# A change to a kernel

A Trainium2 kernel in Tile. Each change is traced through the code before it is run; then its result is given, and at the end why.

## The inputs

The reference program's inputs, by name, type and shape:

~~~text
L0_attn_hidden_states: float32 [8, 256, 256]
L0_attn_Wq: float32 [256, 256]
L0_attn_Wk: float32 [64, 256]
L0_attn_Wv: float32 [64, 256]
L0_attn_Wo: float32 [256, 256]
L0_ffn_gate_w: float32 [16, 256]
L0_ffn_expert_bias: float32 [16]
L0_ffn_w1: float32 [16, 256, 176]
L0_ffn_w2: float32 [16, 176, 256]
L0_ffn_w3: float32 [16, 256, 176]
L0_ffn_sw1: float32 [256, 352]
L0_ffn_sw2: float32 [352, 256]
L0_ffn_sw3: float32 [256, 352]
L0_c: float32 [8, 256]
L0_wmod: float32 [256, 1536]
~~~

## The kernel

This version passes the check below.

~~~python
import math
from contextlib import ExitStack
import concourse.bass as bass
import concourse.tile as tile
from concourse import mybir
from concourse.masks import make_identity
from concourse._compat import with_exitstack
F32 = mybir.dt.float32
AF = mybir.ActivationFunctionType
ALU = mybir.AluOpType
AX = mybir.AxisListType
PSUM = bass.MemoryType.PSUM
P = 128
B, S, HID = 8, 256, 256
NT = S // P
NK = HID // P
H, KV, D = 8, 2, 32
REP = H // KV
NH = H + 2 * KV
SW = 64
SCALAR = 256.0
QK_EPS = 1e-6
LN_EPS = 1e-5
SOFTCAP = 30.0
SIG_MIN = -87.0
E, INTER, NSH = 16, 176, 2
TOPK, G, TOPK_G = 4, 4, 2
EG = E // G
NE = E + NSH
FF = NE * INTER
NFC = (FF + P - 1) // P
GRP = 4
NGRP = (NFC + GRP - 1) // GRP
@with_exitstack
def kernel_body(
    ctx: ExitStack,
    tc: tile.TileContext,
    x_in: bass.AP,
    wqkvT: bass.AP,
    woT: bass.AP,
    gate_wT: bass.AP,
    expert_bias: bass.AP,
    w1: bass.AP,
    w2: bass.AP,
    w3: bass.AP,
    sw1: bass.AP,
    sw2: bass.AP,
    sw3: bass.AP,
    c_in: bass.AP,
    wmod: bass.AP,
    rope: bass.AP,
    out: bass.AP,
):
    nc = tc.nc
    const = ctx.enter_context(tc.tile_pool(name="const", bufs=1))
    keep = ctx.enter_context(tc.tile_pool(name="keep", bufs=B))
    c_sb = const.tile([B, HID], F32)
    nc.sync.dma_start(out=c_sb, in_=c_in)
    xs = []
    for b in range(B):
        xs.append(keep.tile([P, NT, HID], F32, tag="x", name=f"x_{b}"))
    def load_x(b):
        nc.sync.dma_start(out=xs[b], in_=x_in[b].rearrange("(t p) d -> p t d", p=P))
    load_x(0)
    mctx = ctx.enter_context(ExitStack())
    mp = mctx.enter_context(tc.tile_pool(name="modw", bufs=1))
    mps = mctx.enter_context(tc.tile_pool(name="modps", bufs=2, space=PSUM))
    wmod_sb = mp.tile([P, NK, 6 * HID], F32)
    nc.sync.dma_start(out=wmod_sb, in_=wmod.rearrange("(k p) n -> p k n", p=P))
    wqkv_sb = const.tile([P, NK, NH * D], F32)
    nc.sync.dma_start(out=wqkv_sb, in_=wqkvT.rearrange("(k p) n -> p k n", p=P))
    rope_sb = const.tile([P, NT, 2, D], F32)
    nc.sync.dma_start(out=rope_sb, in_=rope.rearrange("(t p) a d -> p t a d", p=P))
    load_x(1)
    wo_sb = const.tile([P, NK, HID], F32)
    nc.sync.dma_start(out=wo_sb, in_=woT.rearrange("(k p) n -> p k n", p=P))
    gw_sb = const.tile([P, NK, E], F32)
    nc.sync.dma_start(out=gw_sb, in_=gate_wT.rearrange("(k p) n -> p k n", p=P))
    bias_sb = const.tile([P, E], F32)
    nc.sync.dma_start(
        out=bias_sb,
        in_=expert_bias.rearrange("(o e) -> o e", o=1).to_broadcast([P, E]),
    )
    for b in range(2, B):
        load_x(b)
    w13_sb = const.tile([P, NK, NE, 2 * INTER], F32)
    w2_sb = const.tile([P, NFC, HID], F32)
    for e0 in range(0, E, EG):
        for half, w in enumerate((w1, w3)):
            for k in range(NK):
                nc.sync.dma_start(
                    out=w13_sb[:, k, e0 : e0 + EG, half * INTER : (half + 1) * INTER],
                    in_=w[e0 : e0 + EG, k * P : (k + 1) * P, :].rearrange("e p h -> p e h"),
                )
    for half, w in enumerate((sw1, sw3)):
        for k in range(NK):
            nc.sync.dma_start(
                out=w13_sb[:, k, E:NE, half * INTER : (half + 1) * INTER],
                in_=w[k * P : (k + 1) * P, :].rearrange("p (s h) -> p s h", s=NSH),
            )
    n_routed = E * INTER // P
    n_shared = NSH * INTER // P
    tail = NSH * INTER - n_shared * P
    w2_rows = w2.rearrange("e h d -> (e h) d")
    for c0 in range(0, n_routed, n_routed // 2):
        c1 = c0 + n_routed // 2
        nc.sync.dma_start(
            out=w2_sb[:, c0:c1, :],
            in_=w2_rows[c0 * P : c1 * P, :].rearrange("(c p) d -> p c d", p=P),
        )
    nc.sync.dma_start(
        out=w2_sb[:, n_routed : n_routed + n_shared, :],
        in_=sw2[0 : n_shared * P, :].rearrange("(c p) d -> p c d", p=P),
    )
    nc.sync.dma_start(out=w2_sb[:tail, NFC - 1, :], in_=sw2[n_shared * P :, :])
    ident = const.tile([P, P], F32)
    make_identity(nc, ident)
    nhalf = const.tile([P, NT * NH], F32)
    nc.gpsimd.memset(nhalf, -0.5)
    cap = const.tile([P, S + P], F32)
    nc.gpsimd.memset(cap, 1.0)
    nc.gpsimd.affine_select(
        out=cap[:, 0:S], in_=cap[:, 0:S], compare_op=ALU.is_ge, fill=-1.0,
        base=0, pattern=[[1, S]], channel_multiplier=-1,
    )
    nc.gpsimd.affine_select(
        out=cap[:, 0:S], in_=cap[:, 0:S], compare_op=ALU.is_ge, fill=-1.0,
        base=SW - 1, pattern=[[-1, S]], channel_multiplier=1,
    )
    nc.gpsimd.tensor_copy(cap[:, S : S + P], cap[:, 0:P])
    pmask = const.tile([P, P], F32)
    nc.gpsimd.memset(pmask, -1.0)
    nc.scalar.activation(pmask, pmask, AF.Exp, scale=SOFTCAP)
    lowG = const.tile([P, G, G], F32)
    lowE = const.tile([P, E, E], F32)
    for low, n in ((lowG, G), (lowE, E)):
        nc.gpsimd.memset(low, 1.0)
        nc.gpsimd.affine_select(
            out=low, in_=low, compare_op=ALU.is_gt, fill=0.0,
            base=0, pattern=[[1, n], [-1, n]], channel_multiplier=0,
        )
    pick = const.tile([B, B, P], F32)
    nc.vector.tensor_copy(pick, ident[0:B, 0:B].unsqueeze(2).to_broadcast([B, B, P]))
    gates = const.tile([B, 2, HID], F32)
    modT = const.tile([P, 4, NK, B], F32)
    mod_sb = mp.tile([B, 6, HID], F32)
    sig = mp.tile([B, HID], F32)
    nc.vector.tensor_scalar(sig, c_sb, SIG_MIN, None, ALU.max)
    nc.scalar.activation(sig, sig, AF.Exp, scale=-1.0)
    nc.vector.tensor_scalar(sig, sig, 1.0, None, ALU.add)
    nc.vector.reciprocal(sig, sig)
    sc = mp.tile([B, HID], F32)
    nc.vector.tensor_tensor(sc, c_sb, sig, ALU.mult)
    pt = mps.tile([P, NK, B], F32, tag="pt", name="scT_ps")
    for k in range(NK):
        nc.tensor.transpose(pt[:, k, :], sc[:, k * P : (k + 1) * P], ident[:B, :B])
    scT = mp.tile([P, NK, B], F32)
    nc.vector.tensor_copy(scT, pt)
    mod_flat = mod_sb.rearrange("p a d -> p (a d)")
    for n in range(3):
        pm = mps.tile([B, 512], F32, tag="pm", name=f"mod_ps_{n}")
        for k in range(NK):
            nc.tensor.matmul(
                out=pm,
                lhsT=scT[:, k, :],
                rhs=wmod_sb[:, k, n * 512 : (n + 1) * 512],
                start=(k == 0),
                stop=(k == NK - 1),
            )
        nc.vector.tensor_copy(mod_flat[:, n * 512 : (n + 1) * 512], pm)
    for a in (1, 4):
        nc.vector.tensor_scalar(mod_sb[:, a, :], mod_sb[:, a, :], 1.0, None, ALU.add)
    pt2 = mps.tile([P, 4, NK, B], F32, tag="pt", name="modT_ps")
    for i, a in enumerate((0, 1, 3, 4)):
        for k in range(NK):
            nc.tensor.transpose(
                pt2[:, i, k, :], mod_sb[:, a, k * P : (k + 1) * P], ident[:B, :B]
            )
    nc.vector.tensor_copy(modT, pt2)
    for i, a in enumerate((2, 5)):
        g = mod_sb[:, a, :]
        sgn = mp.tile([B, HID], F32, tag="sgn", name=f"sgn_{i}")
        nc.vector.tensor_scalar(sgn, g, 0.0, 2.0, ALU.is_ge, ALU.mult)
        mag = mp.tile([B, HID], F32, tag="mag", name=f"mag_{i}")
        nc.vector.scalar_tensor_tensor(mag, g, -1.0, g, ALU.mult, ALU.max)
        nc.vector.tensor_scalar(mag, mag, 0.25, None, ALU.max)
        nc.vector.scalar_tensor_tensor(gates[:, i, :], sgn, -1.0, mag, ALU.add, ALU.mult)
    mctx.close()
    gbs, h2Ts, cws = [], [], []
    with ExitStack() as actx:
        wk = actx.enter_context(tc.tile_pool(name="wk", bufs=2))
        prob = actx.enter_context(tc.tile_pool(name="prob", bufs=3))
        ps_m = actx.enter_context(tc.tile_pool(name="ps_m", bufs=2, space=PSUM))
        ps_s = actx.enter_context(tc.tile_pool(name="ps_s", bufs=2, space=PSUM))
        ps_o = actx.enter_context(tc.tile_pool(name="ps_o", bufs=1, space=PSUM))
        def misc(name):
            return ps_m.tile([P, 512], F32, tag="mm", name=name)
        def layernorm(src, name):
            st = wk.tile([P, NT, 6], F32, tag="ln_st", name=f"st_{name}")
            mv = wk.tile([P, NT, 2], F32, tag="ln_mv", name=f"mv_{name}")
            for t in range(NT):
                nc.vector.bn_stats(st[:, t, :], src[:, t, :])
                nc.vector.bn_aggr(mv[:, t, :], st[:, t, :])
            rs = wk.tile([P, NT, 1], F32, tag="ln_rs", name=f"rs_{name}")
            nc.vector.tensor_scalar(rs, mv[:, :, 1:2], LN_EPS, None, ALU.add)
            nc.gpsimd.tensor_tensor(rs[:, :, 0], rs[:, :, 0], nhalf[:, 0:NT], ALU.pow)
            xn = wk.tile([P, NT, HID], F32, tag="xn", name=f"xn_{name}")
            for t in range(NT):
                nc.vector.tensor_scalar(
                    xn[:, t, :], src[:, t, :], mv[:, t, 0:1], rs[:, t, :],
                    ALU.subtract, ALU.mult,
                )
            return xn
        def transposed(src, name):
            pt = misc(f"pt_{name}").rearrange("p (k s) -> p k s", k=NK)
            for k in range(NK):
                for t in range(NT):
                    nc.tensor.transpose(
                        pt[:, k, t * P : (t + 1) * P], src[:, t, k * P : (k + 1) * P], ident
                    )
            return pt
        def modulate(dst, pt, i, b):
            nc.vector.tensor_scalar(
                dst[:, 0, :], pt[:, 0, :], modT[:, i + 1, 0, b : b + 1],
                modT[:, i, 0, b : b + 1], ALU.mult, ALU.add,
            )
            nc.scalar.activation(
                dst[:, 1, :], pt[:, 1, :], AF.Identity,
                bias=modT[:, i, 1, b : b + 1], scale=modT[:, i + 1, 1, b : b + 1],
            )
        st1, st2, st3 = {}, {}, {}
        def qkv_stage(b):
            xn = layernorm(xs[b], f"a{b}")
            pt = transposed(xn, f"a{b}")
            hT = wk.tile([P, NK, S], F32, tag="hT", name=f"hT_{b}")
            modulate(hT, pt, 0, b)
            raw = wk.tile([P, NT, H + KV, D], F32, tag="raw", name=f"raw_{b}")
            r = wk.tile([P, NT, NH, D], F32, tag="r", name=f"r_{b}")
            for t in range(NT):
                pq = misc(f"pq_{b}_{t}")
                for k in range(NK):
                    nc.tensor.matmul(
                        out=pq[:, 0 : NH * D],
                        lhsT=hT[:, k, t * P : (t + 1) * P],
                        rhs=wqkv_sb[:, k, :],
                        start=(k == 0),
                        stop=(k == NK - 1),
                    )
                pqh = pq[:, 0 : NH * D].rearrange("p (h d) -> p h d", d=D)
                nc.scalar.copy(raw[:, t], pqh[:, 0 : H + KV, :])
                nc.scalar.copy(r[:, t, H + KV : NH, :], pqh[:, H + KV : NH, :])
            rot = wk.tile([P, NT, H + KV, D], F32, tag="scr", name=f"rot_{b}")
            hd = D // 2
            for t in range(NT):
                shape = [P, H + KV, D]
                nc.gpsimd.tensor_tensor(
                    r[:, t, 0 : H + KV, :], raw[:, t],
                    rope_sb[:, t, 0, :].unsqueeze(1).to_broadcast(shape), ALU.mult,
                )
            for lo, hi in ((0, hd), (hd, 0)):
                nc.vector.tensor_tensor(
                    rot[:, :, :, lo : lo + hd], raw[:, :, :, hi : hi + hd],
                    rope_sb[:, :, 1, lo : lo + hd].unsqueeze(2)
                    .to_broadcast([P, NT, H + KV, hd]),
                    ALU.mult,
                )
            nc.vector.tensor_tensor(
                r[:, :, 0 : H + KV, :], r[:, :, 0 : H + KV, :], rot, ALU.add
            )
            rf = r.rearrange("p t h d -> p (t h) d")
            n = NT * NH
            mean = wk.tile([P, n], F32, tag="mean", name=f"mean_{b}")
            nc.vector.tensor_reduce(mean, rf, AX.X, ALU.add)
            nc.vector.tensor_scalar(mean, mean, 1.0 / D, None, ALU.mult)
            nc.vector.tensor_tensor(
                rf, rf, mean.unsqueeze(2).to_broadcast([P, n, D]), ALU.subtract
            )
            sq = wk.tile([P, n, D], F32, tag="scr", name=f"sq_{b}")
            nc.scalar.activation(sq, rf, AF.Square)
            rstd = wk.tile([P, NT, NH], F32, tag="rstd", name=f"rstd_{b}")
            rstdf = rstd.rearrange("p t h -> p (t h)")
            nc.vector.tensor_reduce(rstdf, sq, AX.X, ALU.add)
            nc.vector.tensor_scalar(rstdf, rstdf, 1.0 / D, QK_EPS, ALU.mult, ALU.add)
            nc.gpsimd.tensor_tensor(rstdf, rstdf, nhalf, ALU.pow)
            qn = wk.tile([P, NT, H, D], F32, tag="qn", name=f"qn_{b}")
            nc.vector.tensor_tensor(
                qn, r[:, :, 0:H, :],
                rstd[:, :, 0:H].unsqueeze(3).to_broadcast([P, NT, H, D]), ALU.mult,
            )
            kn = wk.tile([P, NT, KV, REP, D], F32, tag="kn", name=f"kn_{b}")
            for t in range(NT):
                shape = [P, KV, REP, D]
                nc.gpsimd.tensor_tensor(
                    kn[:, t],
                    r[:, t, H : H + KV, :].unsqueeze(2).to_broadcast(shape),
                    rstd[:, t, H : H + KV].unsqueeze(2).unsqueeze(3).to_broadcast(shape),
                    ALU.mult,
                )
            va = wk.tile([P, NT, KV, D + 1], F32, tag="va", name=f"va_{b}", bufs=3)
            nc.gpsimd.memset(va[:, :, :, D : D + 1], 1.0)
            nc.vector.tensor_tensor(
                va[:, :, :, 0:D], r[:, :, H + KV : NH, :],
                rstd[:, :, H + KV : NH].unsqueeze(3).to_broadcast([P, NT, KV, D]), ALU.mult,
            )
            st1[b] = (qn, kn, va)
        def qk_transpose_stage(b):
            qn, kn, va = st1.pop(b)
            qT = wk.tile([P, NK, S], F32, tag="qT", name=f"qT_{b}")
            kT = wk.tile([P, KV, S], F32, tag="kT", name=f"kT_{b}")
            pt = transposed(qn.rearrange("p t h d -> p t (h d)"), f"q{b}")
            nc.scalar.copy(qT, pt)
            pt = transposed(kn.rearrange("p t g r d -> p t (g r d)"), f"k{b}")
            nc.vector.tensor_copy(kT, pt)
            st2[b] = (qT, kT, va)
        def attention_stage(b):
            qT, kT, va = st2.pop(b)
            at = wk.tile([P, NT, H, D], F32, tag="at", name=f"at_{b}")
            scale = SCALAR / math.sqrt(D) / SOFTCAP
            probs, sums = {}, {}
            def scores(pr):
                c = 2 * pr // REP
                ps = ps_s.tile([P, 2, 512], F32, tag="sc", name=f"sc_{b}_{pr}")
                for j in range(2):
                    r0 = ((2 * pr + j) % REP) * D
                    rows = slice(r0, r0 + D)
                    nc.tensor.matmul(
                        out=ps[:, j, 0:S], lhsT=kT[rows, c, 0:P], rhs=qT[rows, c, :],
                        start=True, stop=True,
                    )
                    nc.tensor.matmul(
                        out=ps[:, j, S : S + P], lhsT=kT[rows, c, P:S], rhs=qT[rows, c, P:S],
                        start=True, stop=True,
                    )
                th = prob.tile([P, 2, S + P], F32, tag="th", name=f"th_{b}_{pr}")
                nc.scalar.activation(th, ps[:, :, 0 : S + P], AF.Tanh, scale=scale)
                nc.vector.tensor_tensor(
                    th, th, cap.unsqueeze(1).to_broadcast([P, 2, S + P]), ALU.min
                )
                nc.scalar.activation(th, th, AF.Exp, scale=SOFTCAP)
                probs[pr] = th
            def values(pr):
                pe = probs.pop(pr)
                c = 2 * pr // REP
                pv = ps_o.tile([D + 1, 2, S], F32, tag="pv", name=f"pv_{b}_{pr}")
                nc.tensor.matmul(
                    out=pv, lhsT=va[:, 0, c, :], rhs=pe[:, :, 0:S], start=True, stop=False
                )
                nc.tensor.matmul(
                    out=pv[:, :, P:S], lhsT=va[:, 1, c, :], rhs=pe[:, :, S : S + P],
                    start=False, stop=False,
                )
                nc.tensor.matmul(
                    out=pv[:, :, 0:P], lhsT=va[:, 1, c, :],
                    rhs=pmask.unsqueeze(1).to_broadcast([P, 2, P]),
                    start=False, stop=True,
                )
                vs = prob.tile([D + 1, 2, S], F32, tag="vs", name=f"vs_{b}_{pr}", bufs=2)
                nc.scalar.copy(vs, pv)
                sums[pr] = vs
            def normalise(pr):
                vs = sums.pop(pr)
                po = ps_o.tile([P, NT, 2, 64], F32, tag="po", name=f"po_{b}_{pr}")
                for t in range(NT):
                    for j in range(2):
                        nc.tensor.transpose(
                            po[:, t, j, 0 : D + 1], vs[:, j, t * P : (t + 1) * P],
                            ident[: D + 1, : D + 1],
                        )
                rec = wk.tile([P, NT, 2], F32, tag="rec", name=f"rec_{b}_{pr}")
                nc.vector.reciprocal(rec, po[:, :, :, D])
                nc.vector.tensor_tensor(
                    at[:, :, 2 * pr : 2 * pr + 2, :], po[:, :, :, 0:D],
                    rec.unsqueeze(3).to_broadcast([P, NT, 2, D]), ALU.mult,
                )
            npr = H // 2
            for pr in range(npr + 2):
                if pr < npr:
                    scores(pr)
                if 0 <= pr - 1 < npr:
                    values(pr - 1)
                if pr >= 2:
                    normalise(pr - 2)
            st3[b] = at
        def project_stage(b):
            at = st3.pop(b)
            pg = misc(f"pg_{b}")
            nc.tensor.matmul(
                out=pg, lhsT=pick[:, b, :], rhs=gates.rearrange("p a d -> p (a d)"),
                start=True, stop=True,
            )
            ga = wk.tile([P, HID], F32, tag="ga", name=f"ga_{b}")
            gb = keep.tile([P, HID], F32, tag="gb", name=f"gb_{b}")
            nc.scalar.copy(ga, pg[:, 0:HID])
            nc.scalar.copy(gb, pg[:, HID : 2 * HID])
            pt = transposed(at.rearrange("p t h d -> p t (h d)"), f"o{b}")
            aT = wk.tile([P, NK, S], F32, tag="aT", name=f"aT_{b}")
            nc.scalar.copy(aT, pt)
            pw = misc(f"pw_{b}").rearrange("p (t d) -> p t d", t=NT)
            for t in range(NT):
                for k in range(NK):
                    nc.tensor.matmul(
                        out=pw[:, t, :], lhsT=aT[:, k, t * P : (t + 1) * P], rhs=wo_sb[:, k, :],
                        start=(k == 0), stop=(k == NK - 1),
                    )
            ao = wk.tile([P, NT, HID], F32, tag="ao", name=f"ao_{b}", bufs=1)
            nc.vector.tensor_tensor(
                ao, pw, ga.unsqueeze(1).to_broadcast([P, NT, HID]), ALU.mult
            )
            nc.gpsimd.tensor_tensor(xs[b], xs[b], ao, ALU.add)
            gbs.append(gb)
            st3[b] = layernorm(xs[b], f"f{b}")
        def route_stage(b):
            pt = transposed(st3.pop(b), f"f{b}")
            h2T = keep.tile([P, NK, S], F32, tag="h2T", name=f"h2T_{b}")
            modulate(h2T, pt, 2, b)
            h2Ts.append(h2T)
            pr = misc(f"pr_{b}")[:, 0 : NT * E].rearrange("p (t e) -> p t e", t=NT)
            for t in range(NT):
                for k in range(NK):
                    nc.tensor.matmul(
                        out=pr[:, t, :], lhsT=h2T[:, k, t * P : (t + 1) * P], rhs=gw_sb[:, k, :],
                        start=(k == 0), stop=(k == NK - 1),
                    )
            def small(shape, tag, bufs=2):
                return wk.tile(shape, F32, tag=tag, name=f"{tag}_{b}", bufs=bufs)
            sg = small([P, NT, E], "sg")
            nc.vector.tensor_scalar(sg, pr, SIG_MIN, None, ALU.max)
            nc.scalar.activation(sg, sg, AF.Exp, scale=-1.0)
            nc.vector.tensor_scalar(sg, sg, 1.0, None, ALU.add)
            nc.vector.reciprocal(sg, sg)
            sb = small([P, NT, E], "sb")
            nc.vector.tensor_tensor(
                sb, sg, bias_sb.unsqueeze(1).to_broadcast([P, NT, E]), ALU.add
            )
            gs = small([P, NT, G], "gs")
            nc.vector.tensor_reduce(
                gs, sb.rearrange("p t (g e) -> p t g e", g=G), AX.X, ALU.max
            )
            def beaten(v, n, low, tag):
                shape = [P, NT, n, n]
                mine = v.unsqueeze(3).to_broadcast(shape)
                other = v.unsqueeze(2).to_broadcast(shape)
                gt = small(shape, f"gt{tag}", 1)
                nc.vector.tensor_tensor(gt, other, mine, ALU.is_gt)
                eq = small(shape, f"eq{tag}", 1)
                nc.vector.tensor_tensor(eq, other, mine, ALU.is_equal)
                for t in range(NT):
                    nc.gpsimd.tensor_tensor(eq[:, t], eq[:, t], low, ALU.mult)
                nc.vector.tensor_tensor(gt, gt, eq, ALU.add)
                return gt
            gtg = beaten(gs, G, lowG, "g")
            rg = small([P, NT, G], "rg")
            nc.vector.tensor_reduce(rg, gtg, AX.X, ALU.add)
            gm = small([P, NT, G, EG], "gm")
            nc.vector.tensor_scalar(
                gm, rg.unsqueeze(3).to_broadcast([P, NT, G, EG]), float(TOPK_G), None, ALU.is_lt
            )
            gmf = gm.rearrange("p t g e -> p t (g e)")
            gte = beaten(sb, E, lowE, "e")
            nc.vector.tensor_tensor(
                gte, gte, gmf.unsqueeze(2).to_broadcast([P, NT, E, E]), ALU.mult
            )
            re = small([P, NT, E], "re")
            nc.vector.tensor_reduce(re, gte, AX.X, ALU.add)
            nc.vector.scalar_tensor_tensor(re, re, float(TOPK), gmf, ALU.is_lt, ALU.mult)
            nc.vector.tensor_tensor(re, re, sg, ALU.mult)
            ws = small([P, NT], "ws")
            nc.vector.tensor_reduce(ws, re, AX.X, ALU.add)
            nc.vector.reciprocal(ws, ws)
            cw = keep.tile([P, NT, NE], F32, tag="cw", name=f"cw_{b}")
            nc.gpsimd.memset(cw[:, :, E:NE], 1.0)
            nc.vector.tensor_tensor(
                cw[:, :, 0:E], re, ws.unsqueeze(2).to_broadcast([P, NT, E]), ALU.mult
            )
            cws.append(cw)
        for s in range(B + 2):
            if 0 <= s - 1 < B:
                qk_transpose_stage(s - 1)
            if s < B:
                qkv_stage(s)
            if 0 <= s - 2 < B:
                project_stage(s - 2)
            if 0 <= s - 1 < B:
                attention_stage(s - 1)
            if 0 <= s - 2 < B:
                route_stage(s - 2)
    hp = ctx.enter_context(tc.tile_pool(name="hp", bufs=2))
    sp = ctx.enter_context(tc.tile_pool(name="sp", bufs=3))
    ps_u = ctx.enter_context(tc.tile_pool(name="ps_u", bufs=3, space=PSUM))
    ps_t = ctx.enter_context(tc.tile_pool(name="ps_t", bufs=2, space=PSUM))
    ps_y = ctx.enter_context(tc.tile_pool(name="ps_y", bufs=2, space=PSUM))
    hs, hTs, ys = {}, {}, {}
    def up(u, e):
        b, t = divmod(u, NT)
        if e == 0:
            hs[u] = hp.tile([P, FF], F32, tag="h", name=f"h_{u}")
        pu = ps_u.tile([P, 512], F32, tag="u", name=f"u_{u}_{e}")
        for k in range(NK):
            nc.tensor.matmul(
                out=pu[:, 0 : 2 * INTER],
                lhsT=h2Ts[b][:, k, t * P : (t + 1) * P],
                rhs=w13_sb[:, k, e, :],
                start=(k == 0), stop=(k == NK - 1),
            )
        si = sp.tile([P, INTER], F32, tag="si", name=f"si_{u}_{e}")
        nc.scalar.activation(si, pu[:, 0:INTER], AF.Silu)
        nc.vector.scalar_tensor_tensor(
            hs[u][:, e * INTER : (e + 1) * INTER], si, cws[b][:, t, e : e + 1],
            pu[:, INTER : 2 * INTER], ALU.mult, ALU.mult,
        )
    def chunks(g):
        return [(i, c, min(P, FF - c * P)) for i, c in enumerate(range(g * GRP, min(NFC, (g + 1) * GRP)))]
    def turn(u, g):
        pt = ps_t.tile([P, GRP, P], F32, tag="t", name=f"t_{u}_{g}")
        hT = sp.tile([P, GRP, P], F32, tag="ht", name=f"ht_{u}_{g}")
        for i, c, n in chunks(g):
            nc.tensor.transpose(pt[:n, i, :], hs[u][:, c * P : c * P + n], ident)
        last = chunks(g)
        n = last[0][2]
        dst, src = hT[:n, 0 : len(last), :], pt[:n, 0 : len(last), :]
        if g % 2 == 0:
            nc.vector.tensor_copy(dst, src)
        else:
            nc.scalar.copy(dst, src)
        hTs[u, g] = hT
    def down(u, g):
        b, t = divmod(u, NT)
        if g == 0:
            ys[u] = ps_y.tile([P, 512], F32, tag="y", name=f"y_{u}")
        y = ys[u]
        hT = hTs.pop((u, g))
        for i, c, n in chunks(g):
            nc.tensor.matmul(
                out=y[:, 0:HID], lhsT=hT[:n, i, :], rhs=w2_sb[:n, c, :],
                start=(c == 0), stop=(c == NFC - 1),
            )
        if g == NGRP - 1:
            o = sp.tile([P, HID], F32, tag="o", name=f"out_{u}")
            nc.vector.tensor_tensor(o, y[:, 0:HID], gbs[b], ALU.mult)
            nc.gpsimd.tensor_tensor(o, o, xs[b][:, t, :], ALU.add)
            nc.sync.dma_start(out=out[b, t * P : (t + 1) * P, :], in_=o)
    todo = {}
    nu = B * NT
    for u in range(nu):
        for g in range(NGRP):
            done = u * NE + (min(FF, (g + 1) * GRP * P) - 1) // INTER
            todo.setdefault(done + 2, []).append((turn, u, g))
            todo.setdefault(done + 3, []).append((down, u, g))
    for i in range(nu * NE + 4):
        if i < nu * NE:
            up(*divmod(i, NE))
        for f, u, g in todo.pop(i, ()):
            f(u, g)
    assert not todo
def _rope_tables(np):
    inv = np.float32(1.0) / np.power(
        np.float32(1000000.0), np.arange(0, D, 2, dtype=np.float32) / np.float32(D)
    ).astype(np.float32)
    freqs = np.arange(S, dtype=np.float32)[:, None] * inv[None, :]
    cos, sin = np.cos(freqs), np.sin(freqs)
    return np.stack(
        [np.concatenate([cos, cos], -1), np.concatenate([-sin, sin], -1)], axis=1
    ).astype(np.float32)
def kernel(**inputs):
    import numpy as _np
    import concourse.bacc as _bacc
    import concourse.tile as _tile
    from concourse import mybir as _mybir
    from concourse.bass_utils import run_bass_kernel_spmd as _run
    a = {k: _np.asarray(v) for k, v in inputs.items()}
    feeds = [
        ("x", a["L0_attn_hidden_states"]),
        (
            "wqkvT",
            _np.concatenate([a["L0_attn_Wq"], a["L0_attn_Wk"], a["L0_attn_Wv"]], axis=0).T,
        ),
        ("woT", a["L0_attn_Wo"].T),
        ("gate_wT", a["L0_ffn_gate_w"].T),
        ("expert_bias", a["L0_ffn_expert_bias"]),
        ("w1", a["L0_ffn_w1"]),
        ("w2", a["L0_ffn_w2"]),
        ("w3", a["L0_ffn_w3"]),
        ("sw1", a["L0_ffn_sw1"]),
        ("sw2", a["L0_ffn_sw2"]),
        ("sw3", a["L0_ffn_sw3"]),
        ("c", a["L0_c"]),
        ("wmod", a["L0_wmod"]),
        ("rope", _rope_tables(_np)),
    ]
    nc = _bacc.Bacc("TRN2", target_bir_lowering=False, num_devices=1)
    arrays, args = {}, []
    for name, v in feeds:
        v = _np.ascontiguousarray(v)
        arrays[f"in_{name}_dram"] = v
        args.append(
            nc.dram_tensor(
                f"in_{name}_dram", v.shape, _mybir.dt.from_np(v.dtype), kind="ExternalInput"
            ).ap()
        )
    args.append(nc.dram_tensor("out_0_dram", (B, S, HID), F32, kind="ExternalOutput").ap())
    with _tile.TileContext(nc) as tc:
        kernel_body(tc, *args)
    r = _run(nc, [arrays], core_ids=[0])
    return r.results[0]["out_0_dram"]
~~~

## The check

Each version is built for the chip and then run in the instruction-level simulator with its race detector on. The run must end, and the outputs must be finite and agree with the reference within bounds. A version can fail by a data race, a semaphore race, a deadlock, NaN or inf, wrong values, a read of memory that it has not written, or a refusal by the build. The simulator fills memory that was never written with NaN and refuses most reads of bytes that still belong to an earlier tile. Tile gives a tile its slot at its first write; tiles of one tag take their slots in the order in which the code first writes them, while other ready work may be reordered; a deadlock over slots is found when the kernel is built.

## Change 1, to the kernel above

~~~diff
--- before.py
+++ after.py
@@ -6,6 +6,8 @@
 from concourse.masks import make_identity
 from concourse._compat import with_exitstack
 F32 = mybir.dt.float32
+I32 = mybir.dt.int32
+U32 = mybir.dt.uint32
 AF = mybir.ActivationFunctionType
 ALU = mybir.AluOpType
 AX = mybir.AxisListType
@@ -27,10 +29,15 @@
 TOPK, G, TOPK_G = 4, 4, 2
 EG = E // G
 NE = E + NSH
-FF = NE * INTER
-NFC = (FF + P - 1) // P
-GRP = 4
-NGRP = (NFC + GRP - 1) // GRP
+NTOK = B * S
+CAP = NTOK
+MAXT = TOPK * NTOK // P + E - 1
+ROWS = E * CAP + (MAXT - TOPK * NTOK // P) * P
+W13 = 2 * INTER
+TAIL = INTER - P
+SH = NSH * INTER
+SHC = [(c, min(P, SH - c)) for c in range(0, SH, P)]
+WITHIN = "counts of tokens bound it: see MAXT and ROWS"
 @with_exitstack
 def kernel_body(
     ctx: ExitStack,
@@ -83,36 +90,26 @@
     )
     for b in range(2, B):
         load_x(b)
-    w13_sb = const.tile([P, NK, NE, 2 * INTER], F32)
-    w2_sb = const.tile([P, NFC, HID], F32)
+    w13 = const.tile([P, NK, E, W13], F32)
+    w2a_sb = const.tile([P, E, HID], F32)
+    w2b_sb = const.tile([TAIL, E, HID], F32)
+    sw13_sb = const.tile([P, NK, 2, SH], F32)
+    sw2_sb = const.tile([P, len(SHC), HID], F32)
+    for half, w in enumerate((sw1, sw3)):
+        nc.sync.dma_start(
+            out=sw13_sb[:, :, half, :], in_=w.rearrange("(k p) h -> p k h", p=P)
+        )
+    for i, (c, n) in enumerate(SHC):
+        nc.sync.dma_start(out=sw2_sb[:n, i, :], in_=sw2[c : c + n, :])
     for e0 in range(0, E, EG):
         for half, w in enumerate((w1, w3)):
             for k in range(NK):
                 nc.sync.dma_start(
-                    out=w13_sb[:, k, e0 : e0 + EG, half * INTER : (half + 1) * INTER],
+                    out=w13[:, k, e0 : e0 + EG, half * INTER : (half + 1) * INTER],
                     in_=w[e0 : e0 + EG, k * P : (k + 1) * P, :].rearrange("e p h -> p e h"),
                 )
-    for half, w in enumerate((sw1, sw3)):
-        for k in range(NK):
-            nc.sync.dma_start(
-                out=w13_sb[:, k, E:NE, half * INTER : (half + 1) * INTER],
-                in_=w[k * P : (k + 1) * P, :].rearrange("p (s h) -> p s h", s=NSH),
-            )
-    n_routed = E * INTER // P
-    n_shared = NSH * INTER // P
-    tail = NSH * INTER - n_shared * P
-    w2_rows = w2.rearrange("e h d -> (e h) d")
-    for c0 in range(0, n_routed, n_routed // 2):
-        c1 = c0 + n_routed // 2
-        nc.sync.dma_start(
-            out=w2_sb[:, c0:c1, :],
-            in_=w2_rows[c0 * P : c1 * P, :].rearrange("(c p) d -> p c d", p=P),
-        )
-    nc.sync.dma_start(
-        out=w2_sb[:, n_routed : n_routed + n_shared, :],
-        in_=sw2[0 : n_shared * P, :].rearrange("(c p) d -> p c d", p=P),
-    )
-    nc.sync.dma_start(out=w2_sb[:tail, NFC - 1, :], in_=sw2[n_shared * P :, :])
+    nc.sync.dma_start(out=w2a_sb[:, 0:E, :], in_=w2[:, 0:P, :].rearrange("e p d -> p e d"))
+    nc.sync.dma_start(out=w2b_sb[:, 0:E, :], in_=w2[:, P:INTER, :].rearrange("e p d -> p e d"))
     ident = const.tile([P, P], F32)
     make_identity(nc, ident)
     nhalf = const.tile([P, NT * NH], F32)
@@ -139,6 +136,30 @@
             out=low, in_=low, compare_op=ALU.is_gt, fill=0.0,
             base=0, pattern=[[1, n], [-1, n]], channel_multiplier=0,
         )
+    before = const.tile([P, P], F32)
+    nc.gpsimd.memset(before, 1.0)
+    nc.gpsimd.affine_select(
+        out=before, in_=before, compare_op=ALU.is_gt, fill=0.0,
+        base=0, pattern=[[1, P]], channel_multiplier=-1,
+    )
+    ones = const.tile([P, P], F32)
+    nc.gpsimd.memset(ones, 1.0)
+    first = const.tile([P, E], F32)
+    nc.gpsimd.iota(
+        first, pattern=[[CAP, E]], base=1, channel_multiplier=0,
+        allow_small_or_imprecise_dtypes=True,
+    )
+    tno = const.tile([E, MAXT], F32)
+    nc.gpsimd.iota(
+        tno, pattern=[[1, MAXT]], base=0, channel_multiplier=0,
+        allow_small_or_imprecise_dtypes=True,
+    )
+    upto = const.tile([E, E], F32)
+    nc.gpsimd.memset(upto, 1.0)
+    nc.gpsimd.affine_select(
+        out=upto, in_=upto, compare_op=ALU.is_ge, fill=0.0,
+        base=0, pattern=[[1, E]], channel_multiplier=-1,
+    )
     pick = const.tile([B, B, P], F32)
     nc.vector.tensor_copy(pick, ident[0:B, 0:B].unsqueeze(2).to_broadcast([B, B, P]))
     gates = const.tile([B, 2, HID], F32)
@@ -186,7 +207,19 @@
         nc.vector.tensor_scalar(mag, mag, 0.25, None, ALU.max)
         nc.vector.scalar_tensor_tensor(gates[:, i, :], sgn, -1.0, mag, ALU.add, ALU.mult)
     mctx.close()
-    gbs, h2Ts, cws = [], [], []
+    def apart(ins, group):
+        i = ins.ins if hasattr(ins, "ins") else ins
+        if group in written:
+            tc.declare_no_dep(i, group=group, reason="rows of their own")
+        written.add(group)
+        tc.add_to_no_dep_group(group, i)
+    written = set()
+    gbs, idxs, wks = [], [], []
+    acc = const.tile([P, E], F32)
+    nc.vector.memset(acc, 0.0)
+    xg = tc.dram_tile([ROWS, HID], F32, name="xg")
+    h2s = tc.dram_tile([B, P, NK, S], F32, name="h2s")
+    yg = tc.dram_tile([ROWS, HID], F32, name="yg")
     with ExitStack() as actx:
         wk = actx.enter_context(tc.tile_pool(name="wk", bufs=2))
         prob = actx.enter_context(tc.tile_pool(name="prob", bufs=3))
@@ -314,7 +347,7 @@
             st2[b] = (qT, kT, va)
         def attention_stage(b):
             qT, kT, va = st2.pop(b)
-            at = wk.tile([P, NT, H, D], F32, tag="at", name=f"at_{b}")
+            at = wk.tile([P, NT, H, D], F32, tag="at", name=f"at_{b}", bufs=1)
             scale = SCALAR / math.sqrt(D) / SOFTCAP
             probs, sums = {}, {}
             def scores(pr):
@@ -393,7 +426,7 @@
             nc.scalar.copy(ga, pg[:, 0:HID])
             nc.scalar.copy(gb, pg[:, HID : 2 * HID])
             pt = transposed(at.rearrange("p t h d -> p t (h d)"), f"o{b}")
-            aT = wk.tile([P, NK, S], F32, tag="aT", name=f"aT_{b}")
+            aT = wk.tile([P, NK, S], F32, tag="aT", name=f"aT_{b}", bufs=1)
             nc.scalar.copy(aT, pt)
             pw = misc(f"pw_{b}").rearrange("p (t d) -> p t d", t=NT)
             for t in range(NT):
@@ -411,9 +444,9 @@
             st3[b] = layernorm(xs[b], f"f{b}")
         def route_stage(b):
             pt = transposed(st3.pop(b), f"f{b}")
-            h2T = keep.tile([P, NK, S], F32, tag="h2T", name=f"h2T_{b}")
+            h2T = wk.tile([P, NK, S], F32, tag="h2T", name=f"h2T_{b}")
             modulate(h2T, pt, 2, b)
-            h2Ts.append(h2T)
+            nc.sync.dma_start(out=h2s[b], in_=h2T)
             pr = misc(f"pr_{b}")[:, 0 : NT * E].rearrange("p (t e) -> p t e", t=NT)
             for t in range(NT):
                 for k in range(NK):
@@ -463,16 +496,57 @@
             re = small([P, NT, E], "re")
             nc.vector.tensor_reduce(re, gte, AX.X, ALU.add)
             nc.vector.scalar_tensor_tensor(re, re, float(TOPK), gmf, ALU.is_lt, ALU.mult)
+            pk = misc(f"pk_{b}")[:, 0 : NT * E].rearrange("p (t e) -> p t e", t=NT)
+            for t in range(NT):
+                nc.tensor.matmul(out=pk[:, t, :], lhsT=before, rhs=re[:, t, :], start=True, stop=False)
+                nc.tensor.matmul(out=pk[:, t, :], lhsT=ones, rhs=acc, start=False, stop=True)
+                nc.vector.tensor_tensor(acc, acc, re[:, t, :], ALU.add)
+            row = small([P, NT, E], "row")
+            nc.vector.tensor_tensor(
+                row, pk, first.unsqueeze(1).to_broadcast([P, NT, E]), ALU.add
+            )
+            nc.vector.tensor_tensor(row, row, re, ALU.mult)
+            top = small([P, NT, 8], "top")
+            for t in range(NT):
+                nc.vector.max(top[:, t, :], row[:, t, :])
+            idx = keep.tile([P, NT, TOPK], U32, tag="idx", name=f"idx_{b}")
+            nc.vector.tensor_scalar(idx, top[:, :, 0:TOPK], -1.0, None, ALU.add)
+            h2 = wk.tile([P, NT, HID], F32, tag="h2", name=f"h2_{b}")
+            pb = misc(f"pb_{b}").rearrange("p (t d) -> p t d", t=NT)
+            for t in range(NT):
+                for k in range(NK):
+                    nc.tensor.transpose(
+                        pb[:, t, k * P : (k + 1) * P], h2T[:, k, t * P : (t + 1) * P], ident
+                    )
+            nc.scalar.copy(h2, pb)
+            for t in range(NT):
+                for k in range(TOPK):
+                    put = nc.gpsimd.indirect_dma_start(
+                        out=xg[:, :],
+                        out_offset=bass.IndirectOffsetOnAxis(ap=idx[:, t, k : k + 1], axis=0),
+                        in_=h2[:, t, :], in_offset=None,
+                    )
+                    apart(put, "put")
             nc.vector.tensor_tensor(re, re, sg, ALU.mult)
             ws = small([P, NT], "ws")
             nc.vector.tensor_reduce(ws, re, AX.X, ALU.add)
             nc.vector.reciprocal(ws, ws)
-            cw = keep.tile([P, NT, NE], F32, tag="cw", name=f"cw_{b}")
-            nc.gpsimd.memset(cw[:, :, E:NE], 1.0)
-            nc.vector.tensor_tensor(
-                cw[:, :, 0:E], re, ws.unsqueeze(2).to_broadcast([P, NT, E]), ALU.mult
-            )
-            cws.append(cw)
+            shape = [P, NT, TOPK, E]
+            at_k = small(shape, "at_k", 1)
+            nc.vector.tensor_tensor(
+                at_k, row.unsqueeze(2).to_broadcast(shape),
+                top[:, :, 0:TOPK].unsqueeze(3).to_broadcast(shape), ALU.is_equal,
+            )
+            nc.vector.tensor_tensor(
+                at_k, at_k, re.unsqueeze(2).to_broadcast(shape), ALU.mult
+            )
+            wk4 = keep.tile([P, NT, TOPK], F32, tag="wk4", name=f"wk4_{b}")
+            nc.vector.tensor_reduce(wk4, at_k, AX.X, ALU.add)
+            nc.vector.tensor_tensor(
+                wk4, wk4, ws.unsqueeze(2).to_broadcast([P, NT, TOPK]), ALU.mult
+            )
+            idxs.append(idx)
+            wks.append(wk4)
         for s in range(B + 2):
             if 0 <= s - 1 < B:
                 qk_transpose_stage(s - 1)
@@ -484,74 +558,143 @@
                 attention_stage(s - 1)
             if 0 <= s - 2 < B:
                 route_stage(s - 2)
-    hp = ctx.enter_context(tc.tile_pool(name="hp", bufs=2))
-    sp = ctx.enter_context(tc.tile_pool(name="sp", bufs=3))
-    ps_u = ctx.enter_context(tc.tile_pool(name="ps_u", bufs=3, space=PSUM))
+    tp = ctx.enter_context(tc.tile_pool(name="tp", bufs=1))
+    hp = ctx.enter_context(tc.tile_pool(name="hp", bufs=3))
+    ps_u = ctx.enter_context(tc.tile_pool(name="ps_u", bufs=4, space=PSUM))
     ps_t = ctx.enter_context(tc.tile_pool(name="ps_t", bufs=2, space=PSUM))
     ps_y = ctx.enter_context(tc.tile_pool(name="ps_y", bufs=2, space=PSUM))
-    hs, hTs, ys = {}, {}, {}
-    def up(u, e):
-        b, t = divmod(u, NT)
-        if e == 0:
-            hs[u] = hp.tile([P, FF], F32, tag="h", name=f"h_{u}")
-        pu = ps_u.tile([P, 512], F32, tag="u", name=f"u_{u}_{e}")
+    pc = ps_t.tile([E, 8], F32, tag="t", name="pc")
+    nc.tensor.matmul(out=pc[:, 0:1], lhsT=acc, rhs=ones[:, 0:1], start=True, stop=True)
+    nti = tp.tile([E, 1], I32)
+    nc.vector.tensor_scalar(nti, pc[:, 0:1], float(P - 1), None, ALU.add)
+    nc.vector.tensor_scalar(nti, nti, P.bit_length() - 1, None, ALU.arith_shift_right)
+    ntf = tp.tile([E, 1], F32)
+    nc.vector.tensor_copy(ntf, nti)
+    pc2 = ps_t.tile([E, 8], F32, tag="t", name="pc2")
+    nc.tensor.matmul(out=pc2[:, 0:1], lhsT=upto, rhs=ntf, start=True, stop=True)
+    cum = tp.tile([E, 1], F32)
+    nc.vector.tensor_copy(cum, pc2[:, 0:1])
+    past = tp.tile([E, MAXT], F32)
+    nc.vector.tensor_scalar(past, tno, cum, None, ALU.is_ge)
+    jump = tp.tile([E, 1], F32)
+    nc.vector.tensor_scalar(jump, ntf, -float(P), float(CAP), ALU.mult, ALU.add)
+    pj = ps_t.tile([1, 2, MAXT], F32, tag="t", name="pj")
+    nc.tensor.matmul(out=pj[:, 0, :], lhsT=ones[0:E, 0:1], rhs=past, start=True, stop=True)
+    nc.tensor.matmul(out=pj[:, 1, :], lhsT=jump, rhs=past, start=True, stop=True)
+    tab = tp.tile([1, 2, MAXT], I32)
+    nc.vector.tensor_scalar(tab[:, 0, :], pj[:, 0, :], float(E - 1), None, ALU.min)
+    nc.vector.scalar_tensor_tensor(
+        tab[:, 1, :], tno[0:1, :], float(P), pj[:, 1, :], ALU.mult, ALU.add
+    )
+    ENG = mybir.EngineType
+    xts, hts = {}, {}
+    def fetch(j):
+        r = nc.values_load(
+            tab[0:1, 1, j : j + 1], engines=(ENG.SP,), min_val=0, max_val=ROWS - P,
+            skip_runtime_bounds_check_because=WITHIN,
+        )
+        x = hp.tile([P, HID], F32, tag="xr", name=f"xr_{j}", bufs=4)
+        nc.sync.dma_start(out=x, in_=xg[bass.ds(r, P), :])
+        xts[j] = (x, r)
+    def turn(j):
+        x, r = xts[j]
+        pt = ps_t.tile([P, NK, P], F32, tag="t", name=f"xt_{j}")
+        for k in range(NK):
+            nc.tensor.transpose(pt[:, k, :], x[:, k * P : (k + 1) * P], ident)
+        xT = hp.tile([P, NK, P], F32, tag="xT", name=f"xT_{j}")
+        nc.scalar.copy(xT, pt)
+        xts[j] = (xT, r)
+    def up(j):
+        xT, r = xts.pop(j)
+        e = nc.values_load(
+            tab[0:1, 0, j : j + 1], engines=(ENG.PE,), min_val=0, max_val=E - 1,
+            skip_runtime_bounds_check_because=WITHIN,
+        )
+        pu = ps_u.tile([P, W13], F32, tag="u", name=f"u_{j}")
         for k in range(NK):
             nc.tensor.matmul(
-                out=pu[:, 0 : 2 * INTER],
-                lhsT=h2Ts[b][:, k, t * P : (t + 1) * P],
-                rhs=w13_sb[:, k, e, :],
+                out=pu, lhsT=xT[:, k, :],
+                rhs=w13[:, k, bass.ds(e, 1), :].rearrange("p o h -> p (o h)"),
                 start=(k == 0), stop=(k == NK - 1),
             )
-        si = sp.tile([P, INTER], F32, tag="si", name=f"si_{u}_{e}")
-        nc.scalar.activation(si, pu[:, 0:INTER], AF.Silu)
-        nc.vector.scalar_tensor_tensor(
-            hs[u][:, e * INTER : (e + 1) * INTER], si, cws[b][:, t, e : e + 1],
-            pu[:, INTER : 2 * INTER], ALU.mult, ALU.mult,
+        h = hp.tile([P, INTER], F32, tag="h", name=f"h_{j}")
+        nc.scalar.activation(h, pu[:, 0:INTER], AF.Silu)
+        nc.vector.tensor_tensor(h, h, pu[:, INTER:W13], ALU.mult)
+        hts[j] = (h, e, r)
+    def flip(j):
+        h, e, r = hts[j]
+        ph = ps_t.tile([P, 2, P], F32, tag="t", name=f"ph_{j}")
+        nc.tensor.transpose(ph[:, 0, :], h[:, 0:P], ident)
+        nc.tensor.transpose(ph[:TAIL, 1, :], h[:, P:INTER], ident)
+        hT = hp.tile([P, 2, P], F32, tag="hT", name=f"hT_{j}")
+        nc.vector.tensor_copy(hT[:, 0, :], ph[:, 0, :])
+        nc.scalar.copy(hT[:TAIL, 1, :], ph[:TAIL, 1, :])
+        hts[j] = (hT, e, r)
+    def down(j):
+        h, e, r = hts.pop(j)
+        py = ps_y.tile([P, HID], F32, tag="y", name=f"py_{j}")
+        nc.tensor.matmul(
+            out=py, lhsT=h[:, 0, :], rhs=w2a_sb[:, bass.ds(e, 1), :].rearrange("p o d -> p (o d)"),
+            start=True, stop=False,
         )
-    def chunks(g):
-        return [(i, c, min(P, FF - c * P)) for i, c in enumerate(range(g * GRP, min(NFC, (g + 1) * GRP)))]
-    def turn(u, g):
-        pt = ps_t.tile([P, GRP, P], F32, tag="t", name=f"t_{u}_{g}")
-        hT = sp.tile([P, GRP, P], F32, tag="ht", name=f"ht_{u}_{g}")
-        for i, c, n in chunks(g):
-            nc.tensor.transpose(pt[:n, i, :], hs[u][:, c * P : c * P + n], ident)
-        last = chunks(g)
-        n = last[0][2]
-        dst, src = hT[:n, 0 : len(last), :], pt[:n, 0 : len(last), :]
-        if g % 2 == 0:
-            nc.vector.tensor_copy(dst, src)
-        else:
-            nc.scalar.copy(dst, src)
-        hTs[u, g] = hT
-    def down(u, g):
-        b, t = divmod(u, NT)
-        if g == 0:
-            ys[u] = ps_y.tile([P, 512], F32, tag="y", name=f"y_{u}")
-        y = ys[u]
-        hT = hTs.pop((u, g))
-        for i, c, n in chunks(g):
-            nc.tensor.matmul(
-                out=y[:, 0:HID], lhsT=hT[:n, i, :], rhs=w2_sb[:n, c, :],
-                start=(c == 0), stop=(c == NFC - 1),
-            )
-        if g == NGRP - 1:
-            o = sp.tile([P, HID], F32, tag="o", name=f"out_{u}")
-            nc.vector.tensor_tensor(o, y[:, 0:HID], gbs[b], ALU.mult)
-            nc.gpsimd.tensor_tensor(o, o, xs[b][:, t, :], ALU.add)
-            nc.sync.dma_start(out=out[b, t * P : (t + 1) * P, :], in_=o)
-    todo = {}
-    nu = B * NT
-    for u in range(nu):
-        for g in range(NGRP):
-            done = u * NE + (min(FF, (g + 1) * GRP * P) - 1) // INTER
-            todo.setdefault(done + 2, []).append((turn, u, g))
-            todo.setdefault(done + 3, []).append((down, u, g))
-    for i in range(nu * NE + 4):
-        if i < nu * NE:
-            up(*divmod(i, NE))
-        for f, u, g in todo.pop(i, ()):
-            f(u, g)
-    assert not todo
+        nc.tensor.matmul(
+            out=py, lhsT=h[:TAIL, 1, :],
+            rhs=w2b_sb[:, bass.ds(e, 1), :].rearrange("p o d -> p (o d)"),
+            start=False, stop=True,
+        )
+        y = hp.tile([P, HID], F32, tag="yr", name=f"yr_{j}")
+        nc.vector.tensor_copy(y, py)
+        apart(nc.sync.dma_start(out=yg[bass.ds(r, P), :], in_=y), "done")
+    for j in range(MAXT + 4):
+        if j < MAXT:
+            fetch(j)
+        if 0 <= j - 1 < MAXT:
+            turn(j - 1)
+        if 0 <= j - 2 < MAXT:
+            up(j - 2)
+        if 0 <= j - 3 < MAXT:
+            flip(j - 3)
+        if 0 <= j - 4 < MAXT:
+            down(j - 4)
+    for b0 in range(0, B, NT):
+        h2p = hp.tile([P, NK, NT, S], F32, tag="h2p", name=f"h2p_{b0}", bufs=2)
+        for bb in range(NT):
+            nc.sync.dma_start(out=h2p[:, :, bb, :], in_=h2s[b0 + bb])
+        hsh = hp.tile([P, len(SHC), NT, S], F32, tag="hsh", name=f"hsh_{b0}", bufs=2)
+        for i, (c, n) in enumerate(SHC):
+            pus = [ps_u.tile([P, NT, S], F32, tag="u", name=f"us_{b0}_{i}_{a}") for a in range(2)]
+            for a in range(2):
+                for k in range(NK):
+                    nc.tensor.matmul(
+                        out=pus[a][:n], lhsT=sw13_sb[:, k, a, c : c + n], rhs=h2p[:, k],
+                        start=(k == 0), stop=(k == NK - 1),
+                    )
+            si = hp.tile([P, NT, S], F32, tag="sis", name=f"sis_{b0}_{i}", bufs=2)
+            nc.scalar.activation(si[:n], pus[0][:n], AF.Silu)
+            nc.vector.tensor_tensor(hsh[:n, i], si[:n], pus[1][:n], ALU.mult)
+        for bb in range(NT):
+            b = b0 + bb
+            for t in range(NT):
+                py = ps_y.tile([P, HID], F32, tag="y", name=f"pz_{b}_{t}")
+                for i, (c, n) in enumerate(SHC):
+                    nc.tensor.matmul(
+                        out=py, lhsT=hsh[:n, i, bb, t * P : (t + 1) * P], rhs=sw2_sb[:n, i, :],
+                        start=(i == 0), stop=(i == len(SHC) - 1),
+                    )
+                o = hp.tile([P, HID], F32, tag="o", name=f"o_{b}_{t}")
+                got = hp.tile([P, TOPK, HID], F32, tag="got", name=f"got_{b}_{t}")
+                for k in range(TOPK):
+                    nc.gpsimd.indirect_dma_start(
+                        out=got[:, k, :], out_offset=None, in_=yg[:, :],
+                        in_offset=bass.IndirectOffsetOnAxis(ap=idxs[b][:, t, k : k + 1], axis=0),
+                    )
+                    nc.vector.scalar_tensor_tensor(
+                        o, got[:, k, :], wks[b][:, t, k : k + 1], py if k == 0 else o,
+                        ALU.mult, ALU.add,
+                    )
+                nc.vector.tensor_tensor(o, o, gbs[b], ALU.mult)
+                nc.vector.tensor_tensor(o, o, xs[b][:, t, :], ALU.add)
+                nc.sync.dma_start(out=out[b, t * P : (t + 1) * P, :], in_=o)
 def _rope_tables(np):
     inv = np.float32(1.0) / np.power(
         np.float32(1000000.0), np.arange(0, D, 2, dtype=np.float32) / np.float32(D)
~~~

### Trace

1. Hunks in order.
- Types: adds `I32`, `U32`.
- Constants: `NTOK = CAP = 2048`, `MAXT = 4*2048/128 + 15 = 79`, `ROWS = 16*2048 + 15*128 = 34688`, `W13 = 352`, `TAIL = 48`, `SH = 352`, `SHC = [(0,128),(128,128),(256,96)]`.
- Weights: `w13` [128,2,16,352], `w2a_sb`, `w2b_sb` [48,16,256], `sw13_sb`, `sw2_sb` replace `w13_sb` and `w2_sb`.
- New const tiles `before`, `ones`, `first`, `tno`, `upto`.
- `apart`, `acc`, and DRAM tiles `xg`, `yg` [34688,256] and `h2s`.
- `at` and `aT` go to `bufs=1`.
- `h2T` moves from `keep` to `wk` and is stored to `h2s[b]`.
- Routing: `pk`, `row`, `top`, `idx`, `h2`, `pb` (tag "mm"), scatter into `xg`, `wk4`.
- Expert phase: pools `ps_u` 4, `ps_t` 2, `ps_y` 2; tile table `tab`; `fetch`/`turn`/`up`/`flip`/`down`; shared experts; gather from `yg`.

2. PSUM. The attention phase holds mm 2 + sc 2×2 + pv 1 + po 1 = 8 banks, unchanged. The expert phase holds 4 + 2 + 2 = 8. The largest "u" tile is `pus`, 2×256×4 = 2048 B; `pj` is 632 B; `xt` and `ph` are 1024 B. Each fits one bank.

3. SBUF per partition.
- Old weights: 50688 + 25600 = 76288 B. New weights: 45056 + 16384 + 16384 + 5632 + 3072 = 86528 B, up 10240.
- New constants add about 1.6 KiB.
- `keep` loses `h2T` (8×2048 = 16384 B) and `cw`.
- `wk` gains `h2T` 4096, `h2` 4096, `at_k` 512 and small tiles, and loses 4096 from `at` and `aT`.
- The attention phase ends within about 1 KiB of the passing code.
- The `modw` phase grows by about 12 KiB less 16 KiB. `hp` is about 2×4096 + 2×6144 + 2×2048 + 3×4096 plus some 20 KiB, smaller than `wk` and `prob` together.

No clear overflow appears.

4. Can `bufs=1` on `at` or `aT` deadlock? In trip s, `project_stage(s-2)` reads `at_{s-2}` through `transposed` before `attention_stage(s-1)` first writes `at_{s-1}`. `aT` is written and consumed inside one `project_stage`. In `route_stage` the "mm" tiles `pt`, `pr`, `pk`, `pb` are each read (by `modulate`, `sg`, `row`, `h2`) before the tile two later is written. In the final phase "u" has two live tiles per `i` against 4 slots. No cycle forms.

5. Accumulation in `pk`. For t=0 a `start=True` matmul is followed by its `start=False` partner; t=1 begins afterwards in the same bank. The Trainium skill, PSUM — Partial Sum Buffer, states that a first matmul clears the bits and not the data, so the finished columns of t=0 survive. `acc` is read by `lhsT=ones, rhs=acc` and then updated on VectorE; both are accesses of one tracked tile, so Tile orders them. `pk` is the number of earlier tokens that chose e.

6. Which rows of `xg` are written? `row = (pk + e*2048 + 1) * re`, `top` takes the largest values, and `idx = top - 1 = e*2048 + rank`. Two groups of 4 experts leave 8 candidates, of which 4 have rank below `TOPK`, so every token has four distinct rows. With `cnt_e` tokens on expert e, the scatter writes rows `e*2048` to `e*2048 + cnt_e - 1`, 8192 rows in all. They are unique across all DMAs, so `apart(put, "put")` drops only edges between disjoint rows. The diff has no other writer of `xg`: no memset and no zero-fill DMA follows `xg = tc.dram_tile([ROWS, HID], F32, name="xg")`.

7. The tile table. `nti = (cnt_e + 127) >> 7` and `cum` is the inclusive prefix. `past[e,j] = (j >= cum_e)`, so `tab[0,j]` is the expert of tile j, clipped to 15. `tab[1,j] = 128*j + Σ past*(2048 - 128*nt_e)`.
- j=0: row 0 when expert 0 has tokens.
- A middle tile of expert e: `e*2048 + 128*(j - cum_{e-1})`.
- With T = Σ nt_e, a tile j ≥ T has all 16 terms: `32768 + 128*(j - T)`.
- T ≥ 64, so the last tile j=78 starts at 34560 at most, which is `ROWS - P`.

The bounds hold, and tiles are disjoint, which covers `apart(..., "done")`.

8. What does `fetch` read? `nc.sync.dma_start(out=x, in_=xg[bass.ds(r, P), :])` moves all 128 rows for each of 79 tiles: 79×128 = 10112 distinct rows against 8192 written. So 1920 fetched rows were never written, whatever the routing. Take `cnt_0 = 500`: nt=4, and j=3 reads rows 384..511, of which 500..511 are unwritten. Any tile j ≥ T reads rows from 32768 up, which no `idx` reaches, since its maximum is 32767. The first such read is at the latest the last tile of the first expert whose count is not a multiple of 128. This is a read of unwritten DRAM on every schedule.

9. What follows if that DMA is not refused? Unwritten memory is NaN in the simulator. `turn` puts those rows through `nc.tensor.transpose` into `xt`; `up` uses them as `lhsT` columns, so the matching rows of `pu`, `h`, `py` and `yr` are NaN. A matmul keeps token rows apart, and the gather reads only `idx` rows of `yg`, all of them inside written tiles. `out` could stay finite, yet NaN passes through TensorE, `AF.Silu` and VectorE on the way. The Trainium skill does not say whether the simulator stops at the DMA or at the first engine result. The stated rule is that unwritten memory is filled with NaN; `xg` is a fresh DRAM tile.

10. Remaining reads.
- `hT[:TAIL, 1, :]` is written and read on 48 partitions only, matching `w2b_sb`.
- `sw2_sb[:96, 2]`, `si[:n]` and `hsh[:n, i]` are written and read with the same n.
- `h2s[b]` is stored for all 8 batches before `h2p` loads it.
- The two copies out of `ph`, VectorE and ScalarE on one bank, belong to one tile, which Tile serializes.
- `rhs=h2p[:, k]` has 512 columns, one bank.
- GpSimd touches only SBUF and DRAM. `scalar_tensor_tensor` on `tab` and `o` has one PSUM input each.
- The build's handling of 79 `values_load` registers on SP and PE and of the `U32` conversion is not printed.

11. Weighing. Slots, banks, indices and bounds close. The certain fault is in step 8: 1920 rows of `xg` that nothing wrote are fetched and computed on. A builder refusal is possible but rests on nothing printed. The open point is how the fault is reported. A DMA from a fresh DRAM tile most likely delivers the NaN fill, which then appears in `xr`, `xt` and `pu`; refusal as an unwritten read is the close second. The version is expected to fail with NaN on the way.

Verdict before the run: it produces NaN or inf (chance of passing: 17 in 100).

### Result

The version produced NaN or inf.

~~~text
NonfiniteError: xg_221 has 256 nan elements, 0.78125%
~~~

## Why change 1 failed

Another version passed the same check. Against the failing version (the hunks that bear on the fault; 6 others are left out):

~~~diff
--- before.py
+++ after.py
@@ -214,12 +214,20 @@
         written.add(group)
         tc.add_to_no_dep_group(group, i)
     written = set()
-    gbs, idxs, wks = [], [], []
+    gbs, wks = [], []
     acc = const.tile([P, E], F32)
+    place = const.tile([P, NTOK // P, TOPK], F32)
     nc.vector.memset(acc, 0.0)
-    xg = tc.dram_tile([ROWS, HID], F32, name="xg")
+    hrow = tc.dram_tile([NTOK, HID], F32, name="hrow")
+    listed = tc.dram_tile([ROWS, WORD], I32, name="listed")
+    token = const.tile([P, NTOK // P, WORD], I32)
+    nc.gpsimd.iota(token, pattern=[[P, NTOK // P], [0, WORD]], base=0, channel_multiplier=1)
+    none = mp.tile([P, ROWS // P * WORD], I32)
+    nc.gpsimd.memset(none, 0)
+    nc.sync.dma_start(out=listed.rearrange("(p n) w -> p (n w)", p=P), in_=none)
+    mctx.close()
     h2s = tc.dram_tile([B, P, NK, S], F32, name="h2s")
-    yg = tc.dram_tile([ROWS, HID], F32, name="yg")
+    yg = tc.dram_tile([MAXT * P, HID], F32, name="yg")
     with ExitStack() as actx:
         wk = actx.enter_context(tc.tile_pool(name="wk", bufs=2))
         prob = actx.enter_context(tc.tile_pool(name="prob", bufs=3))
@@ -519,12 +527,15 @@
                         pb[:, t, k * P : (k + 1) * P], h2T[:, k, t * P : (t + 1) * P], ident
                     )
             nc.scalar.copy(h2, pb)
+            nc.sync.dma_start(
+                out=hrow[b * S : (b + 1) * S, :].rearrange("(t p) d -> p t d", p=P), in_=h2
+            )
             for t in range(NT):
                 for k in range(TOPK):
                     put = nc.gpsimd.indirect_dma_start(
-                        out=xg[:, :],
+                        out=listed[:, :],
                         out_offset=bass.IndirectOffsetOnAxis(ap=idx[:, t, k : k + 1], axis=0),
-                        in_=h2[:, t, :], in_offset=None,
+                        in_=token[:, b * NT + t, :], in_offset=None,
                     )
                     apart(put, "put")
             nc.vector.tensor_tensor(re, re, sg, ALU.mult)
@@ -587,14 +600,43 @@
         tab[:, 1, :], tno[0:1, :], float(P), pj[:, 1, :], ALU.mult, ALU.add
     )
     ENG = mybir.EngineType
+    pe = ps_t.tile([P, E], F32, tag="t", name="pe")
+    nc.tensor.matmul(out=pe, lhsT=ones, rhs=acc, start=True, stop=True)
+    free_i = tp.tile([P, E], I32)
+    nc.vector.tensor_scalar(free_i, pe, float(P - 1), None, ALU.add)
+    nc.vector.tensor_scalar(free_i, free_i, P.bit_length() - 1, None, ALU.arith_shift_right)
+    free = tp.tile([P, E], F32)
+    nc.vector.tensor_copy(free, free_i)
+    nc.vector.tensor_scalar(free, free, float(P), -float(CAP), ALU.mult, ALU.add)
+    shape = [P, NTOK // P * TOPK, E - 1]
+    placef = place.rearrange("p n k -> p (n k)")
+    skip = tp.tile(shape, F32)
+    edge = tp.tile([P, E], F32)
+    nc.vector.tensor_scalar(edge, first, -1.5, None, ALU.add)
+    nc.vector.tensor_tensor(
+        skip, placef.unsqueeze(2).to_broadcast(shape),
+        edge[:, 1:E].unsqueeze(1).to_broadcast(shape), ALU.is_gt,
+    )
+    nc.vector.tensor_tensor(
+        skip, skip, free[:, 0 : E - 1].unsqueeze(1).to_broadcast(shape), ALU.mult
+    )
+    moved = tp.tile([P, NTOK // P * TOPK], F32)
+    nc.vector.tensor_reduce(moved, skip, AX.X, ALU.add)
+    back = tp.tile([P, NTOK // P, TOPK], U32)
+    nc.vector.tensor_tensor(back.rearrange("p n k -> p (n k)"), moved, placef, ALU.add)
     xts, hts = {}, {}
     def fetch(j):
         r = nc.values_load(
             tab[0:1, 1, j : j + 1], engines=(ENG.SP,), min_val=0, max_val=ROWS - P,
             skip_runtime_bounds_check_because=WITHIN,
         )
-        x = hp.tile([P, HID], F32, tag="xr", name=f"xr_{j}", bufs=4)
-        nc.sync.dma_start(out=x, in_=xg[bass.ds(r, P), :])
+        who = hp.tile([P, WORD], I32, tag="who", name=f"who_{j}", bufs=6)
+        nc.sync.dma_start(out=who, in_=listed[bass.ds(r, P), :])
+        x = hp.tile([P, HID], F32, tag="xr", name=f"xr_{j}", bufs=6)
+        nc.gpsimd.indirect_dma_start(
+            out=x, out_offset=None, in_=hrow[:, :],
+            in_offset=bass.IndirectOffsetOnAxis(ap=who[:, 0:1].bitcast(U32), axis=0),
+        )
         xts[j] = (x, r)
     def turn(j):
         x, r = xts[j]
~~~

`xg` is written only by the scatter `indirect_dma_start(out=xg[:, :], ...)`, which fills rows `e*2048` to `e*2048 + cnt_e - 1`, 8192 rows in all. `fetch` reads whole windows, `in_=xg[bass.ds(r, P), :]`: 79 × 128 = 10112 distinct rows, so 1920 have no writer. The deciding rule comes from the check: unwritten memory holds NaN, and the message shows the run stopping on NaN in `xg` itself. 256 / 0.78125% = 32768 = 128 × 256 elements, one window with exactly one NaN row, likely the last tile of an expert whose count is 127 modulo 128. The original kernel ran every expert densely and had no such buffer.

The repair drops `xg`. `listed` is zero-filled from `none`, the scatter writes `token` numbers into it, and `fetch` gathers `hrow` through `who`. Padding entries name token 0, and all 2048 rows of `hrow` are stored from `h2`, so every fetched byte is written: a cure.

On a chip (not run) the final gather takes only `idx` rows of `yg`, but `turn` transposes the stale rows. The Trainium skill, TensorE: Matmul & The Clock Gate, describes a transpose as a matmul against the identity and does not say whether a stale NaN spreads to other tokens, so harm is unsettled.

The trace in hindsight. The forecast was right. Step 8 decided it: 10112 rows fetched against 8192 written, 1920 unwritten on any routing. Only step 11's guess of where the NaN would appear is shown false. The result settles step 9's doubt: the run stops on `xg` itself, likely at the `fetch` DMA, rather than in `xr`, `xt` or `pu` as step 11 guessed, and reports NaN rather than an unwritten read. Step 9's "keeps token rows apart" is not established for the transposes in `turn`, which run over the token partitions; not run. Step 3 left the SBUF margin open, and step 10 left the `values_load` registers and the `U32` conversion to unprinted builder behaviour; the build accepted them. No second fault was named.

To carry over. When a change scatters tokens into a fresh DRAM tile by data-dependent counts and reads it back in fixed 128-row windows, count rows written against rows fetched. Find the line that writes the padding of each expert's last tile and the spare tiles.
